# A change to a kernel

A Trainium2 kernel in Tile for eight cores. Each change is traced through the code before it is run; then its result is given, and at the end why.

## The inputs

From the reference program:

~~~python
kernel_name = 'mk_perceiver_d1_seqx_r8_755cec'
~~~

The reference program's inputs, by name, type and shape, before any split over the cores:

~~~text
x: bfloat16 [16, 64, 512]
ctx_4096: bfloat16 [16, 128, 512]
L0_xattn_Wq: bfloat16 [512, 4096]
L0_xattn_Wk: bfloat16 [512, 512]
L0_xattn_Wv: bfloat16 [512, 512]
L0_xattn_Wo: bfloat16 [4096, 512]
L0_attn_wq: bfloat16 [512, 512]
L0_attn_wk: bfloat16 [512, 512]
L0_attn_wv: bfloat16 [512, 512]
L0_attn_wo: bfloat16 [512, 512]
L0_ffn_router_weight: bfloat16 [64, 512]
L0_ffn_router_bias: bfloat16 [64]
L0_ffn_expert_bias: bfloat16 [64, 512]
~~~

## The kernel

This version passes the check below.

~~~python
import numpy as np
import ml_dtypes
import concourse.bass as bass
from concourse import mybir
from concourse.kernels.custom_comms.mesh import tile_mesh_allgather_device
BF = mybir.dt.bfloat16
F32 = mybir.dt.float32
ALU = mybir.AluOpType
ACTF = mybir.ActivationFunctionType
AX = mybir.AxisListType
NEG = -1.0e30
def input_shard_spec():
    return {
        "x": (("core_a", "core_b", "hbm"), None, None),
        "ctx_4096": (("core_a", "core_b", "hbm"), None, None),
    }
def _tables():
    inv = 1.0 / 10000.0 ** (np.arange(0, 16, 2).astype(np.float32) / 16)
    p = np.arange(128)
    t = np.arange(128) % 64
    f = inv[(p % 16) // 2][:, None] * t[None, :].astype(np.float32)
    cos = np.cos(f)
    sin = np.sin(f) * np.where(p % 2 == 0, -1.0, 1.0)[:, None]
    perm = np.zeros((128, 128), np.float32)
    perm[p, p ^ 1] = 1.0
    hm = (p[:, None] // 16 == np.arange(8)[None, :]).astype(np.float32)
    ident = np.eye(128, dtype=np.float32)
    q = np.arange(128) % 64
    k = np.arange(512) % 64
    cmask = np.where(k[None, :] <= q[:, None], 0.0, NEG)
    return np.concatenate([ident, perm, cos, sin, hm, cmask], 1).astype(ml_dtypes.bfloat16)
def kernel(tc, ins, outs):
    nc = tc.nc
    cb_d = nc.inline_tensor(_tables(), name="cbt")
    V, S, T, G = nc.vector, nc.scalar, nc.tensor, nc.gpsimd
    S.preload_act_table_set("natural_log_exp_and_others")
    with (
        tc.sbuf_pool(name="w", bufs=1) as wp,
        tc.sbuf_pool(name="wk", bufs=2) as kp,
        tc.sbuf_pool(name="st", bufs=4) as sp,
        tc.psum_pool(name="psy", bufs=1) as py,
    ):
        x = wp.tile([128, 512], BF, name="x")
        ctx = wp.tile([128, 2, 512], BF, name="ctx")
        idt = wp.tile([128, 128], BF, name="idt")
        cb = wp.tile([128, 904], BF, name="cb")
        wk = wp.tile([128, 4, 512], BF, name="wk")
        wv = wp.tile([128, 4, 512], BF, name="wv")
        wq = [[wp.tile([128, 4, 512], BF, name=f"wq{g}_{i}") for i in range(2)] for g in range(4)]
        wo = [[wp.tile([128, 4, 512], BF, name=f"wo{g}_{i}") for i in range(2)] for g in range(4)]
        wqr = ins["L0_xattn_Wq"].rearrange("(c p) n -> p c n", p=128)
        wor = ins["L0_xattn_Wo"].rearrange("(c p) n -> p c n", p=128)
        r4 = lambda n: ins[n].rearrange("(c p) n -> p c n", p=128)
        ld = nc.sync.dma_start
        ld(out=x[:], in_=ins["x"].rearrange("b s d -> (b s) d"))
        ld(out=idt[:], in_=cb_d[:, 0:128])
        ld(out=ctx[:], in_=ins["ctx_4096"].rearrange("b k d -> k b d"))
        ld(out=wv[:], in_=r4("L0_xattn_Wv"))
        ld(out=wk[:], in_=r4("L0_xattn_Wk"))
        for g in range(4):
            for i in range(2):
                o = g * 1024 + i * 512
                ld(out=wq[g][i][:], in_=wqr[:, :, o:o + 512])
        def ld_wo(g):
            for i in range(2):
                o = g * 8 + i * 4
                ld(out=wo[g][i][:], in_=wor[:, o:o + 4, :])
        ld_wo(0)
        ld_wo(1)
        aw = {}
        for n in ("wk", "wq"):
            aw[n] = wp.tile([128, 4, 512], BF, name="a" + n)
            ld(out=aw[n][:], in_=r4("L0_attn_" + n))
        ld_wo(2)
        ld_wo(3)
        rw = wp.tile([64, 512], BF, name="rw")
        rbB = wp.tile([128, 64], BF, name="rbB")
        eb = wp.tile([64, 512], BF, name="eb")
        ld(out=cb[:], in_=cb_d[:, 128:1032])
        ld(out=rw[:], in_=ins["L0_ffn_router_weight"][:, :])
        for n in ("wv", "wo"):
            aw[n] = wp.tile([128, 4, 512], BF, name="a" + n)
            ld(out=aw[n][:], in_=r4("L0_attn_" + n))
        ld(out=eb[:], in_=ins["L0_ffn_expert_bias"][:, :])
        ld(out=rbB[:], in_=ins["L0_ffn_router_bias"][:].unsqueeze(0).to_broadcast([128, 64]))
        ident = idt[:]
        perm = cb[:, 0:128]
        cosT = cb[:, 128:256]
        sinT = cb[:, 256:384]
        hm = cb[:, 384:392]
        cmask = cb[:, 392:904]
        epsc = wp.tile([128, 1], F32, name="epsc")
        V.memset(epsc[:], 1e-5)
        onep = wp.tile([128, 128], BF, name="onep")
        onem = wp.tile([128, 128], BF, name="onem")
        V.memset(onep[:], 1.0 / 512)
        V.memset(onem[:], -1.0 / 512)
        BUFS = {"a": 2, "s": 3, "pt": 1, "ot": 1, "m": 2, "t": 2, "z": 3}
        cur = [None]
        def bank(tag, shape, dt=F32, bufs=None):
            bufs = BUFS[tag]
            return cur[0].tile(shape, dt, tag=tag, name=tag, bufs=bufs)
        def ln_stats(src):
            st = sp.tile([128, 6], F32, name="bst")
            mv = sp.tile([128, 2], F32, name="mv")
            V.bn_stats(out=st[:], in_=src)
            V.bn_aggr(out=mv[:], in_=st[:])
            rstd = sp.tile([128, 1], F32, name="rstd")
            S.activation(rstd[:], mv[:, 1:2], ACTF.Ln, bias=epsc[:])
            S.activation(rstd[:], rstd[:], ACTF.Exp, scale=-0.5)
            return mv, rstd
        def ln_apply(out, src, mv, rstd):
            V.tensor_scalar(out, src, mv[:, 0:1], rstd[:], op0=ALU.subtract, op1=ALU.mult)
        def transpose4(dst_fn, src, tag="a"):
            pt = bank(tag, [128, 4, 128], BF)
            for c in range(4):
                T.transpose(pt[:, c, :], src[:, c * 128:(c + 1) * 128], ident)
            dst_fn(pt)
        NP = 6
        pbuf = [[wp.tile([128, 256], BF, name=f"pb{b}_{i}") for i in range(NP)] for b in range(2)]
        for i in range(NP):
            G.memset(pbuf[0][i][:, 192:256], 0.0)
            G.memset(pbuf[1][i][:, 0:64], 0.0)
        hsT = wp.tile([128, 4, 384], BF, name="hsT")
        xn = wp.tile([128, 512], BF, name="xn")
        vs = wp.tile([128, 3, 512], BF, name="vs")
        kt = wp.tile([128, 4, 384], BF, name="kt")
        y = py.tile([128, 4, 128], F32, name="y")
        sc = 1.0 / np.sqrt(128.0)
        qts, otss, pbs, ptsd = {}, {}, {}, {}
        pcount = [0, 0]
        def A(g, i):
            if i == 0:
                qts[g] = kp.tile([128, 2, 8, 64], BF, name="qt")
            ps = bank("a", [128, 4, 2, 64], bufs=1)
            for h in range(4):
                for c in range(4):
                    T.matmul(ps[:, h, :, :], wq[g][i][:, c, h * 128:(h + 1) * 128],
                             hsT[:, c, 128:256], start=(c == 0), stop=(c == 3))
            S.activation(qts[g][:, :, i * 4:(i + 1) * 4, :], ps[:].rearrange("p h b s -> p b h s"), ACTF.Copy, scale=sc)
        def B(u):
            g, b = divmod(u, 2)
            lo = 0 if b == 0 else 64
            pbs[u] = []
            for half in range(2):
                ss = bank("s", [128, 2, 192], bufs=4)
                for j in range(2):
                    hp = half * 2 + j
                    T.matmul(ss[:, j, :], qts[g][:, b, 2 * hp:2 * hp + 2, :], kt[:, g, b * 192:(b + 1) * 192], start=True, stop=True)
                nm = sp.tile([128, 2], F32, name="nm")
                V.tensor_reduce(nm[:], ss[:], axis=AX.X, op=ALU.max, negate=True)
                sm = sp.tile([128, 2], F32, name="sm")
                for j in range(2):
                    pb = pbuf[b][pcount[b] % NP]
                    pcount[b] += 1
                    pbs[u].append(pb)
                    S.activation(pb[:, lo:lo + 192], ss[:, j, :], ACTF.Exp, bias=nm[:, j:j + 1], scale=1.0,
                                 accum_out=sm[:, j:j + 1])
                rs = sp.tile([128, 2], F32, name="rs")
                V.reciprocal(rs[:], sm[:])
                for j in range(2):
                    pb = pbs[u][half * 2 + j]
                    V.tensor_scalar(pb[:, lo:lo + 192], pb[:, lo:lo + 192], rs[:, j:j + 1], None, op0=ALU.mult)
        def C(u):
            pt = bank("pt", [128, 2, 4, 128], BF, bufs=1)
            for hp in range(4):
                for blk in range(2):
                    T.transpose(pt[:, blk, hp, :], pbs[u][hp][:, blk * 128:(blk + 1) * 128], ident)
            ptsd[u] = kp.tile([128, 2, 512], BF, name="pts")
            V.tensor_copy(ptsd[u][:], pt[:].rearrange("p k j q -> p k (j q)"))
        def D(u):
            g, b = divmod(u, 2)
            if b == 0:
                otss[g] = kp.tile([128, 8, 2, 64], BF, name="ots")
            ot = bank("ot", [128, 8, 64], bufs=1)
            vi = (0, 1) if b == 0 else (1, 2)
            for blk in range(2):
                T.matmul(ot[:].rearrange("p h s -> p (h s)"), vs[:, vi[blk], g * 128:(g + 1) * 128], ptsd[u][:, blk, :],
                         start=(blk == 0), stop=(blk == 1))
            S.copy(otss[g][:, :, b, :], ot[:])
        def E0():
            for j in range(4):
                T.matmul(y[:, j, :], x[:, j * 128:(j + 1) * 128], ident, start=(j == 0), stop=False, skip_group_check=True)
        def E(g, i, js=range(4)):
            for j in js:
                for h in range(4):
                    T.matmul(y[:, j, :], wo[g][i][:, h, j * 128:(j + 1) * 128], otss[g][:, i * 4 + h, :, :], start=False,
                             stop=(g == 3 and i == 1 and h == 3), skip_group_check=True)
        with tc.psum_pool(name="psa", bufs=1) as pa, tc.manual_schedule(engines={mybir.EngineType.PE}):
            cur[0] = pa
            transpose4(lambda pt: V.tensor_copy(hsT[:, :, 0:128], pt[:]), ctx[:, 0, :], "s")
            transpose4(lambda pt: S.copy(hsT[:, :, 256:384], pt[:]), ctx[:, 1, :], "s")
            mv, rstd = ln_stats(x[:])
            ln_apply(xn[:], x[:], mv, rstd)
            transpose4(lambda pt: V.tensor_copy(hsT[:, :, 128:256], pt[:]), xn[:], "s")
            def VV(t):
                ps = bank("s", [128, 512])
                for c in range(4):
                    T.matmul(ps[:], hsT[:, c, t * 128:(t + 1) * 128], wv[:, c, :], start=(c == 0), stop=(c == 3))
                V.tensor_copy(vs[:, t, :], ps[:])
            VV(0)
            VV(2)
            VV(1)
            for g in range(4):
                ps = bank("s", [128, 512])
                for c in range(4):
                    T.matmul(ps[:, 0:384], wk[:, c, g * 128:(g + 1) * 128], hsT[:, c, :], start=(c == 0), stop=(c == 3))
                S.copy(kt[:, g, :], ps[:, 0:384])
            A(0, 0)
            A(0, 1)
            E0()
            for u in range(8):
                g, b = divmod(u, 2)
                B(u)
                if u >= 1:
                    C(u - 1)
                if g < 3:
                    A(g + 1, b)
                if u >= 3 and u < 6:
                    E((u - 3) // 2, (u - 3) % 2)
                if u == 7:
                    E(1, 1)
                if u >= 1:
                    D(u - 1)
            E(2, 0)
            C(7)
            E(2, 1)
            D(7)
            for j in range(4):
                E(3, 0, [j])
                E(3, 1, [j])
        vbd = wp.tile([128, 2, 16, 34], BF, name="vbd")
        G.memset(vbd[:], 0.0)
        G.memset(vbd[0:64, :, :, 32:33], 1.0)
        G.memset(vbd[64:128, :, :, 33:34], 1.0)
        wsum = {}
        for n in ("wk", "wq"):
            h0 = kp.tile([128, 512], F32, name="h0")
            h1 = kp.tile([128, 512], F32, name="h1")
            wsum[n] = wp.tile([128, 512], BF, name="ws" + n)
            G.tensor_tensor(h0[:], aw[n][:, 0, :], aw[n][:, 1, :], op=ALU.add)
            G.tensor_tensor(h1[:], aw[n][:, 2, :], aw[n][:, 3, :], op=ALU.add)
            G.tensor_tensor(wsum[n][:], h0[:], h1[:], op=ALU.add)
        BUFS.update({"kq": 2, "pm": 1, "s": 2, "pt": 1, "po": 1})
        with tc.psum_pool(name="psb", bufs=1, reuse_waits="tile") as pb_, tc.manual_schedule(engines={mybir.EngineType.PE}):
            cur[0] = pb_
            rst = sp.tile([64, 6], F32, name="rst")
            rmv = sp.tile([64, 2], F32, name="rmv")
            V.bn_stats(out=rst[:], in_=rw[:])
            V.bn_aggr(out=rmv[:], in_=rst[:])
            rwc = wp.tile([64, 512], BF, name="rwc")
            V.tensor_scalar(rwc[:], rw[:], rmv[:, 0:1], None, op0=ALU.subtract)
            rwT = wp.tile([128, 4, 64], BF, name="rwT")
            xT = wp.tile([128, 4, 128], BF, name="xT")
            sq = wp.tile([128, 4, 128], BF, name="sq")
            for j in range(4):
                if j % 2 == 0:
                    V.tensor_copy(xT[:, j, :], y[:, j, :])
                else:
                    S.copy(xT[:, j, :], y[:, j, :])
                V.tensor_tensor(sq[:, j, :], xT[:, j, :], xT[:, j, :], op=ALU.mult)
            kq = [bank("kq", [128, 2, 2, 128]) for _ in range(2)]
            def KQ(c, js, first=False, last=False):
                for i, n in enumerate(("wk", "wq")):
                    for j in js:
                        T.matmul(kq[c // 2][:, c % 2, i, :], aw[n][:, j, c * 128:(c + 1) * 128], xT[:, j, :],
                                 start=(j == 0 and i == 0 and c % 2 == 0), stop=False, skip_group_check=True)
            def KQm(c):
                for i, n in enumerate(("wk", "wq")):
                    T.matmul(kq[c // 2][:, c % 2, i, :], wsum[n][:, c * 128:(c + 1) * 128], nmB[:],
                             start=False, stop=True, skip_group_check=True)
            KQ(0, (0, 1, 2))
            KQ(1, (0, 1, 2))
            st = bank("pm", [128, 2, 128])
            for j in range(4):
                T.matmul(st[:, 0, :], onem[:], xT[:, j, :], start=(j == 0), stop=(j == 3))
            for j in range(4):
                T.matmul(st[:, 1, :], onep[:], sq[:, j, :], start=(j == 0), stop=(j == 3))
            nmB = wp.tile([128, 128], BF, name="nmB")
            S.copy(nmB[:], st[:, 0, :])
            msq = wp.tile([128, 128], F32, name="msq")
            V.tensor_tensor(msq[:], nmB[:], nmB[:], op=ALU.mult)
            var = wp.tile([128, 128], F32, name="var")
            V.tensor_tensor(var[:], st[:, 1, :], msq[:], op=ALU.subtract)
            V.tensor_scalar(var[:], var[:], 0.0, None, op0=ALU.max)
            S.activation(var[:], var[:], ACTF.Ln, bias=epsc[:])
            rsB = wp.tile([128, 128], BF, name="rsB")
            S.activation(rsB[:], var[:], ACTF.Exp, scale=-0.5)
            cosB = wp.tile([128, 128], BF, name="cosB")
            sinB = wp.tile([128, 128], BF, name="sinB")
            V.tensor_tensor(cosB[:], cosT, rsB[:], op=ALU.mult)
            V.tensor_tensor(sinB[:], sinT, rsB[:], op=ALU.mult)
            xs = wp.tile([128, 4, 128], BF, name="xs")
            b4 = lambda a: a.unsqueeze(1).to_broadcast([128, 4, 128])
            G.tensor_tensor(xs[:], xT[:], b4(nmB[:]), op=ALU.add)
            G.tensor_tensor(xs[:], xs[:], b4(rsB[:]), op=ALU.mult)
            KQ(0, (3,))
            KQ(1, (3,))
            KQ(2, range(4))
            KQ(3, range(4))
            rot = wp.tile([128, 4, 2, 128], BF, name="rot")
            ke = wp.tile([128, 4, 2, 8, 64], BF, name="ke")
            raws = [None] * 4
            b2 = lambda a: a.unsqueeze(1).to_broadcast([128, 2, 128])
            def evac_raw(c):
                raws[c] = kp.tile([128, 2, 128], BF, name="raw", bufs=4)
                S.copy(raws[c][:], kq[c // 2][:, c % 2])
            def perm_rope(c):
                pp = bank("pm", [128, 2, 128])
                T.matmul(pp[:].rearrange("p a t -> p (a t)"), perm, raws[c][:].rearrange("p a t -> p (a t)"), start=True, stop=True)
                t1 = kp.tile([128, 2, 128], BF, name="t1")
                t2 = kp.tile([128, 2, 128], BF, name="t2")
                V.tensor_tensor(t1[:], raws[c][:], b2(cosB[:]), op=ALU.mult)
                V.tensor_tensor(t2[:], pp[:], b2(sinB[:]), op=ALU.mult)
                V.tensor_tensor(rot[:, c], t1[:], t2[:], op=ALU.add)
                for b in range(2):
                    G.tensor_tensor(ke[:, c, b], rot[:, c, 0, b * 64:(b + 1) * 64].unsqueeze(1).to_broadcast([128, 8, 64]),
                                    hm.unsqueeze(2).to_broadcast([128, 8, 64]), op=ALU.mult)
            ss, ps_, on = {}, {}, {}
            onT = wp.tile([128, 4, 128], BF, name="onT")
            def M(c):
                ss[c] = bank("s", [128, 8, 64])
                T.matmul(ss[c][:].rearrange("p h k -> p (h k)"), ident, cmask, start=True, stop=False, skip_group_check=True)
            def SC(c):
                for b in range(2):
                    T.matmul(ss[c][b * 64:(b + 1) * 64].rearrange("p h k -> p (h k)"), rot[:, c, 1, b * 64:(b + 1) * 64],
                             ke[:, c, b].rearrange("p h k -> p (h k)"), start=False, stop=False, skip_group_check=True)
            def N(c):
                nm = sp.tile([128, 8], BF, name="nm8")
                V.tensor_reduce(nm[:], ss[c][:], axis=AX.X, op=ALU.max, negate=True)
                T.matmul(ss[c][:], ident, nm[:].unsqueeze(2).to_broadcast([128, 8, 64]), start=False, stop=True, skip_group_check=True)
                p = kp.tile([128, 4, 128], BF, name="p")
                S.activation(p[:].rearrange("p c k -> p (c k)"), ss[c][:].rearrange("p h k -> p (h k)"), ACTF.Exp, scale=0.25)
                ps_[c] = p
            def TP(c):
                pt = bank("pt", [128, 4, 128], BF)
                for r in range(4):
                    T.transpose(pt[:, r, :], ps_[c][:, r, :], ident)
                pT = kp.tile([128, 4, 128], BF, name="pT")
                S.copy(pT[:], pt[:])
                ps_[c] = pT
            def PV(c):
                po = bank("po", [128, 4, 34])
                for r in range(4):
                    for b in range(2):
                        T.matmul(po[b * 64:(b + 1) * 64, r, :], ps_[c][:, r, b * 64:(b + 1) * 64], vbd[:, b, c * 4 + r, :],
                                 start=True, stop=True)
                rs = sp.tile([128, 4, 2], F32, name="rs8")
                V.reciprocal(rs[:], po[:, :, 32:34])
                on[c] = kp.tile([128, 4, 2, 16], BF, name="on")
                V.tensor_tensor(on[c][:], po[:, :, 0:32].rearrange("p c (t d) -> p c t d", t=2),
                                rs[:].unsqueeze(3).to_broadcast([128, 4, 2, 16]), op=ALU.mult)
            def OT(c):
                pt2 = bank("pt", [128, 128], BF)
                T.transpose(pt2[:], on[c][:].rearrange("p c t d -> p (c t d)"), ident)
                V.tensor_copy(onT[:, c, :], pt2[:])
            def R0():
                T.matmul(y[:].rearrange("p j t -> p (j t)"), ident, xT[:].rearrange("p j t -> p (j t)"), start=True, stop=False,
                         skip_group_check=True)
                for j in range(4):
                    T.matmul(x2[:, j * 128:(j + 1) * 128], xT[:, j, :], ident, start=(j == 0), stop=False, skip_group_check=True)
            def W(c):
                T.matmul(x2[:], onT[:, c, :], aw["wo"][:, c, :], start=False, stop=(c == 3), skip_group_check=True)
                for j in range(4):
                    T.matmul(y[:, j, :], aw["wo"][:, c, j * 128:(j + 1) * 128], onT[:, c, :], start=False, stop=(c == 3),
                             skip_group_check=True)
            def VV2():
                ps = bank("kq", [128, 512])
                for j in range(4):
                    T.matmul(ps[:], xs[:, j, :], aw["wv"][:, j, :], start=(j == 0), stop=(j == 3))
                pv = ps[:].rearrange("p (j t d) -> p j t d", t=2, d=16)
                for b in range(2):
                    for t in range(2):
                        S.copy(vbd[t * 64:(t + 1) * 64, b, :, t * 16:(t + 1) * 16], pv[b * 64:(b + 1) * 64, :, t, :])
            for c in range(4):
                KQm(c)
                evac_raw(c)
            pr = bank("pt", [128, 4, 64], BF)
            for c in range(4):
                T.transpose(pr[:, c, :], rwc[:, c * 128:(c + 1) * 128], ident[0:64, 0:64])
            S.copy(rwT[:], pr[:])
            perm_rope(0)
            M(0)
            perm_rope(1)
            M(1)
            SC(0)
            perm_rope(2)
            VV2()
            N(0)
            SC(1)
            perm_rope(3)
            x2 = bank("kq", [128, 512])
            R0()
            N(1)
            TP(0)
            M(2)
            SC(2)
            PV(0)
            TP(1)
            N(2)
            M(3)
            SC(3)
            OT(0)
            PV(1)
            W(0)
            N(3)
            TP(2)
            OT(1)
            PV(2)
            W(1)
            TP(3)
            OT(2)
            PV(3)
            W(2)
            OT(3)
            W(3)
            st6 = sp.tile([128, 6], F32, name="bst")
            mv = sp.tile([128, 2], F32, name="mv")
            V.bn_stats(out=st6[:], in_=x2[:])
            V.bn_aggr(out=mv[:], in_=st6[:])
            rstd = sp.tile([128, 1], F32, name="rstd")
            S.activation(rstd[:], mv[:, 1:2], ACTF.Ln, bias=epsc[:])
            S.activation(rstd[:], rstd[:], ACTF.Exp, scale=-0.5)
            x2T = wp.tile([128, 4, 128], BF, name="x2T")
            for j in range(4):
                S.copy(x2T[:, j, :], y[:, j, :])
            lg = bank("s", [128, 64])
            for j in range(4):
                T.matmul(lg[:], x2T[:, j, :], rwT[:, j, :], start=(j == 0), stop=(j == 3))
            lgn = wp.tile([128, 64], F32, name="lgn")
            V.scalar_tensor_tensor(lgn[:], lg[:], rstd[:], rbB[:], op0=ALU.mult, op1=ALU.add)
            m8 = sp.tile([128, 8], F32, name="m8")
            V.max(out=m8[:], in_=lgn[:])
            nm = sp.tile([128, 1], F32, name="nmr")
            V.tensor_scalar(nm[:], m8[:, 0:1], -1.0, None, op0=ALU.mult)
            e = wp.tile([128, 64], F32, name="e")
            se = sp.tile([128, 1], F32, name="se")
            S.activation(e[:], lgn[:], ACTF.Exp, bias=nm[:], accum_out=se[:])
            rep = wp.tile([128, 64], F32, name="rep")
            V.match_replace(out=rep[:], in_to_replace=m8[:], in_values=lgn[:], imm_value=-3.0e38)
            wd = wp.tile([128, 64], BF, name="wd")
            ws = sp.tile([128, 1], F32, name="ws")
            V.scalar_tensor_tensor(wd[:], rep[:], -3.0e38, e[:], op0=ALU.is_equal, op1=ALU.mult, accum_out=ws[:])
            pw = bank("pt", [64, 128], BF)
            T.transpose(pw[:], wd[:], ident)
            wdT = wp.tile([64, 128], BF, name="wdT")
            V.tensor_copy(wdT[:], pw[:])
            rse = sp.tile([128, 1], F32, name="rse")
            V.reciprocal(rse[:], se[:])
            a = sp.tile([128, 1], F32, name="a")
            V.scalar_tensor_tensor(a[:], ws[:], rse[:], rstd[:], op0=ALU.mult, op1=ALU.mult)
            bb = sp.tile([128, 1], F32, name="bb")
            V.scalar_tensor_tensor(bb[:], mv[:, 0:1], -1.0, a[:], op0=ALU.mult, op1=ALU.mult)
            a1 = sp.tile([128, 1], F32, name="a1")
            V.tensor_scalar(a1[:], a[:], 1.0, None, op0=ALU.add)
            t = wp.tile([128, 512], F32, name="t")
            S.activation(t[:], x2[:], ACTF.Identity, scale=a1[:], bias=bb[:])
            pm = bank("po", [128, 512])
            T.matmul(pm[:], wdT[:], eb[:], start=True, stop=True)
            fin = wp.tile([128, 512], BF, name="fin")
            V.scalar_tensor_tensor(fin[:], pm[:], rse[:], t[:], op0=ALU.mult, op1=ALU.add)
        every = wp.tile([128, 8, 512], BF, name="every")
        tile_mesh_allgather_device(tc, every[:], fin[:], "R p f -> S p R f", replica_groups=[list(range(8))])
        nc.sync.dma_start(out=outs[0].rearrange("(r b) s d -> (b s) r d", r=8), in_=every[:])
~~~

## The check

Each version is built for the chip and then run in the instruction-level simulator with its race detector on. The run must end, and the outputs must be finite and agree with the reference within bounds. A version can fail by a data race, a semaphore race, a deadlock, NaN or inf, wrong values, a read of memory that it has not written, or a refusal by the build. The simulator fills memory that was never written with NaN and refuses most reads of bytes that still belong to an earlier tile. Tile gives a tile its slot at its first write; tiles of one tag take their slots in the order in which the code first writes them, while other ready work may be reordered; a deadlock over slots is found when the kernel is built.

## Change 1, to the kernel above

~~~diff
--- before.py
+++ after.py
@@ -23,12 +23,12 @@
     sin = np.sin(f) * np.where(p % 2 == 0, -1.0, 1.0)[:, None]
     perm = np.zeros((128, 128), np.float32)
     perm[p, p ^ 1] = 1.0
-    hm = (p[:, None] // 16 == np.arange(8)[None, :]).astype(np.float32)
+    opar = np.concatenate([np.tile((p // 16) % 2 == t, (128, 1)) for t in range(2)], 1).astype(np.float32)
     ident = np.eye(128, dtype=np.float32)
     q = np.arange(128) % 64
     k = np.arange(512) % 64
     cmask = np.where(k[None, :] <= q[:, None], 0.0, NEG)
-    return np.concatenate([ident, perm, cos, sin, hm, cmask], 1).astype(ml_dtypes.bfloat16)
+    return np.concatenate([ident, perm, cos, sin, opar, cmask], 1).astype(ml_dtypes.bfloat16)
 def kernel(tc, ins, outs):
     nc = tc.nc
     cb_d = nc.inline_tensor(_tables(), name="cbt")
@@ -43,7 +43,7 @@
         x = wp.tile([128, 512], BF, name="x")
         ctx = wp.tile([128, 2, 512], BF, name="ctx")
         idt = wp.tile([128, 128], BF, name="idt")
-        cb = wp.tile([128, 904], BF, name="cb")
+        cb = wp.tile([128, 1152], BF, name="cb")
         wk = wp.tile([128, 4, 512], BF, name="wk")
         wv = wp.tile([128, 4, 512], BF, name="wv")
         wq = [[wp.tile([128, 4, 512], BF, name=f"wq{g}_{i}") for i in range(2)] for g in range(4)]
@@ -76,26 +76,27 @@
         rw = wp.tile([64, 512], BF, name="rw")
         rbB = wp.tile([128, 64], BF, name="rbB")
         eb = wp.tile([64, 512], BF, name="eb")
-        ld(out=cb[:], in_=cb_d[:, 128:1032])
+        ld(out=cb[:], in_=cb_d[:, 128:1280])
         ld(out=rw[:], in_=ins["L0_ffn_router_weight"][:, :])
         for n in ("wv", "wo"):
             aw[n] = wp.tile([128, 4, 512], BF, name="a" + n)
-            ld(out=aw[n][:], in_=r4("L0_attn_" + n))
+        ld(out=aw["wv"][:], in_=r4("L0_attn_wv"))
+        for c in range(4):
+            ld(out=aw["wo"][c * 32:(c + 1) * 32, :, :],
+               in_=ins["L0_attn_wo"][c * 128:(c + 1) * 128, :].rearrange("(r q) n -> q r n", q=32))
         ld(out=eb[:], in_=ins["L0_ffn_expert_bias"][:, :])
         ld(out=rbB[:], in_=ins["L0_ffn_router_bias"][:].unsqueeze(0).to_broadcast([128, 64]))
         ident = idt[:]
         perm = cb[:, 0:128]
         cosT = cb[:, 128:256]
         sinT = cb[:, 256:384]
-        hm = cb[:, 384:392]
-        cmask = cb[:, 392:904]
+        opar = cb[:, 384:640]
+        cmask = cb[:, 640:1152]
         epsc = wp.tile([128, 1], F32, name="epsc")
         V.memset(epsc[:], 1e-5)
-        onep = wp.tile([128, 128], BF, name="onep")
         onem = wp.tile([128, 128], BF, name="onem")
-        V.memset(onep[:], 1.0 / 512)
         V.memset(onem[:], -1.0 / 512)
-        BUFS = {"a": 2, "s": 3, "pt": 1, "ot": 1, "m": 2, "t": 2, "z": 3}
+        BUFS = {"a": 2, "s": 2, "pt": 1, "ot": 1, "m": 2, "t": 2, "z": 3}
         cur = [None]
         def bank(tag, shape, dt=F32, bufs=None):
             bufs = BUFS[tag]
@@ -125,7 +126,8 @@
         xn = wp.tile([128, 512], BF, name="xn")
         vs = wp.tile([128, 3, 512], BF, name="vs")
         kt = wp.tile([128, 4, 384], BF, name="kt")
-        y = py.tile([128, 4, 128], F32, name="y")
+        ys = [py.tile([128, 2, 128], F32, name=f"y{i}") for i in range(2)]
+        yj = lambda j: ys[j // 2][:, j % 2, :]
         sc = 1.0 / np.sqrt(128.0)
         qts, otss, pbs, ptsd = {}, {}, {}, {}
         pcount = [0, 0]
@@ -143,7 +145,7 @@
             lo = 0 if b == 0 else 64
             pbs[u] = []
             for half in range(2):
-                ss = bank("s", [128, 2, 192], bufs=4)
+                ss = bank("s", [128, 2, 192])
                 for j in range(2):
                     hp = half * 2 + j
                     T.matmul(ss[:, j, :], qts[g][:, b, 2 * hp:2 * hp + 2, :], kt[:, g, b * 192:(b + 1) * 192], start=True, stop=True)
@@ -180,11 +182,11 @@
             S.copy(otss[g][:, :, b, :], ot[:])
         def E0():
             for j in range(4):
-                T.matmul(y[:, j, :], x[:, j * 128:(j + 1) * 128], ident, start=(j == 0), stop=False, skip_group_check=True)
+                T.matmul(yj(j), x[:, j * 128:(j + 1) * 128], ident, start=(j % 2 == 0), stop=False, skip_group_check=True)
         def E(g, i, js=range(4)):
             for j in js:
                 for h in range(4):
-                    T.matmul(y[:, j, :], wo[g][i][:, h, j * 128:(j + 1) * 128], otss[g][:, i * 4 + h, :, :], start=False,
+                    T.matmul(yj(j), wo[g][i][:, h, j * 128:(j + 1) * 128], otss[g][:, i * 4 + h, :, :], start=False,
                              stop=(g == 3 and i == 1 and h == 3), skip_group_check=True)
         with tc.psum_pool(name="psa", bufs=1) as pa, tc.manual_schedule(engines={mybir.EngineType.PE}):
             cur[0] = pa
@@ -226,22 +228,24 @@
             C(7)
             E(2, 1)
             D(7)
-            for j in range(4):
-                E(3, 0, [j])
-                E(3, 1, [j])
-        vbd = wp.tile([128, 2, 16, 34], BF, name="vbd")
+            for js in ((0, 1), (2, 3)):
+                E(3, 0, js)
+                E(3, 1, js)
+        vbd = wp.tile([128, 2, 16, 32], BF, name="vbd")
         G.memset(vbd[:], 0.0)
-        G.memset(vbd[0:64, :, :, 32:33], 1.0)
-        G.memset(vbd[64:128, :, :, 33:34], 1.0)
+        onesbd = wp.tile([128, 32], BF, name="onesbd")
+        G.memset(onesbd[:], 0.0)
+        G.memset(onesbd[0:64, 0:16], 1.0)
+        G.memset(onesbd[64:128, 16:32], 1.0)
         wsum = {}
-        for n in ("wk", "wq"):
+        for n in ("wk", "wq", "wv"):
             h0 = kp.tile([128, 512], F32, name="h0")
             h1 = kp.tile([128, 512], F32, name="h1")
             wsum[n] = wp.tile([128, 512], BF, name="ws" + n)
             G.tensor_tensor(h0[:], aw[n][:, 0, :], aw[n][:, 1, :], op=ALU.add)
             G.tensor_tensor(h1[:], aw[n][:, 2, :], aw[n][:, 3, :], op=ALU.add)
             G.tensor_tensor(wsum[n][:], h0[:], h1[:], op=ALU.add)
-        BUFS.update({"kq": 2, "pm": 1, "s": 2, "pt": 1, "po": 1})
+        BUFS.update({"kq": 2, "pm": 1, "s": 3, "x2": 1})
         with tc.psum_pool(name="psb", bufs=1, reuse_waits="tile") as pb_, tc.manual_schedule(engines={mybir.EngineType.PE}):
             cur[0] = pb_
             rst = sp.tile([64, 6], F32, name="rst")
@@ -252,178 +256,159 @@
             V.tensor_scalar(rwc[:], rw[:], rmv[:, 0:1], None, op0=ALU.subtract)
             rwT = wp.tile([128, 4, 64], BF, name="rwT")
             xT = wp.tile([128, 4, 128], BF, name="xT")
-            sq = wp.tile([128, 4, 128], BF, name="sq")
+            for h in range(2):
+                S.copy(xT[:, 2 * h:2 * h + 2, :], ys[h][:])
+            kq = {n: bank("kq", [128, 4, 128]) for n in ("wk", "wq")}
+            def KQ(n, cs, js):
+                for c in cs:
+                    for j in js:
+                        T.matmul(kq[n][:, c, :], aw[n][:, j, c * 128:(c + 1) * 128], xT[:, j, :],
+                                 start=(j == 0 and c == 0), stop=False, skip_group_check=True)
+            def KQm(n):
+                for c in range(4):
+                    T.matmul(kq[n][:, c, :], wsum[n][:, c * 128:(c + 1) * 128], nmB[:], start=False, stop=True, skip_group_check=True)
+            KQ("wk", range(4), (0, 1))
+            mb = bank("pm", [128, 128])
             for j in range(4):
-                if j % 2 == 0:
-                    V.tensor_copy(xT[:, j, :], y[:, j, :])
-                else:
-                    S.copy(xT[:, j, :], y[:, j, :])
-                V.tensor_tensor(sq[:, j, :], xT[:, j, :], xT[:, j, :], op=ALU.mult)
-            kq = [bank("kq", [128, 2, 2, 128]) for _ in range(2)]
-            def KQ(c, js, first=False, last=False):
-                for i, n in enumerate(("wk", "wq")):
-                    for j in js:
-                        T.matmul(kq[c // 2][:, c % 2, i, :], aw[n][:, j, c * 128:(c + 1) * 128], xT[:, j, :],
-                                 start=(j == 0 and i == 0 and c % 2 == 0), stop=False, skip_group_check=True)
-            def KQm(c):
-                for i, n in enumerate(("wk", "wq")):
-                    T.matmul(kq[c // 2][:, c % 2, i, :], wsum[n][:, c * 128:(c + 1) * 128], nmB[:],
-                             start=False, stop=True, skip_group_check=True)
-            KQ(0, (0, 1, 2))
-            KQ(1, (0, 1, 2))
-            st = bank("pm", [128, 2, 128])
+                T.matmul(mb[:], onem[:], xT[:, j, :], start=(j == 0), stop=(j == 3))
+            nmB = wp.tile([128, 128], BF, name="nmB")
+            S.copy(nmB[:], mb[:])
+            x2 = bank("x2", [128, 512])
             for j in range(4):
-                T.matmul(st[:, 0, :], onem[:], xT[:, j, :], start=(j == 0), stop=(j == 3))
-            for j in range(4):
-                T.matmul(st[:, 1, :], onep[:], sq[:, j, :], start=(j == 0), stop=(j == 3))
-            nmB = wp.tile([128, 128], BF, name="nmB")
-            S.copy(nmB[:], st[:, 0, :])
-            msq = wp.tile([128, 128], F32, name="msq")
-            V.tensor_tensor(msq[:], nmB[:], nmB[:], op=ALU.mult)
-            var = wp.tile([128, 128], F32, name="var")
-            V.tensor_tensor(var[:], st[:, 1, :], msq[:], op=ALU.subtract)
-            V.tensor_scalar(var[:], var[:], 0.0, None, op0=ALU.max)
-            S.activation(var[:], var[:], ACTF.Ln, bias=epsc[:])
-            rsB = wp.tile([128, 128], BF, name="rsB")
-            S.activation(rsB[:], var[:], ACTF.Exp, scale=-0.5)
-            cosB = wp.tile([128, 128], BF, name="cosB")
-            sinB = wp.tile([128, 128], BF, name="sinB")
-            V.tensor_tensor(cosB[:], cosT, rsB[:], op=ALU.mult)
-            V.tensor_tensor(sinB[:], sinT, rsB[:], op=ALU.mult)
-            xs = wp.tile([128, 4, 128], BF, name="xs")
-            b4 = lambda a: a.unsqueeze(1).to_broadcast([128, 4, 128])
-            G.tensor_tensor(xs[:], xT[:], b4(nmB[:]), op=ALU.add)
-            G.tensor_tensor(xs[:], xs[:], b4(rsB[:]), op=ALU.mult)
-            KQ(0, (3,))
-            KQ(1, (3,))
-            KQ(2, range(4))
-            KQ(3, range(4))
-            rot = wp.tile([128, 4, 2, 128], BF, name="rot")
-            ke = wp.tile([128, 4, 2, 8, 64], BF, name="ke")
-            raws = [None] * 4
+                T.matmul(x2[:, j * 128:(j + 1) * 128], xT[:, j, :], ident, start=(j == 0), stop=False, skip_group_check=True)
+            mv, rstd = ln_stats(x2[:])
+            rs4 = sp.tile([128, 1], F32, name="rs4")
+            G.tensor_scalar(rs4[:], rstd[:], 0.25, None, op0=ALU.mult)
+            drs = wp.tile([128, 128], BF, name="drs")
+            V.tensor_scalar(drs[:], ident, rstd[:], None, op0=ALU.mult)
+            KQ("wk", range(4), (2, 3))
+            KQm("wk")
+            raw = {n: wp.tile([128, 4, 128], BF, name="raw" + n) for n in ("wk", "wq")}
+            rot = {n: wp.tile([128, 4, 128], BF, name="rot" + n) for n in ("wk", "wq")}
+            ke = wp.tile([128, 4, 2, 128], BF, name="ke")
+            rsP = wp.tile([128, 2, 128], BF, name="rsP")
             b2 = lambda a: a.unsqueeze(1).to_broadcast([128, 2, 128])
-            def evac_raw(c):
-                raws[c] = kp.tile([128, 2, 128], BF, name="raw", bufs=4)
-                S.copy(raws[c][:], kq[c // 2][:, c % 2])
-            def perm_rope(c):
-                pp = bank("pm", [128, 2, 128])
-                T.matmul(pp[:].rearrange("p a t -> p (a t)"), perm, raws[c][:].rearrange("p a t -> p (a t)"), start=True, stop=True)
+            def evac_raw(n):
+                for h in range(2):
+                    S.copy(raw[n][:, 2 * h:2 * h + 2, :], kq[n][:, 2 * h:2 * h + 2, :])
+            def perm_rope(n, h, pool, viaact):
+                sl = slice(2 * h, 2 * h + 2)
+                pp = bank("s", [128, 2, 128])
+                T.matmul(pp[:].rearrange("p a t -> p (a t)"), perm, raw[n][:, sl].rearrange("p a t -> p (a t)"), start=True, stop=True)
                 t1 = kp.tile([128, 2, 128], BF, name="t1")
                 t2 = kp.tile([128, 2, 128], BF, name="t2")
-                V.tensor_tensor(t1[:], raws[c][:], b2(cosB[:]), op=ALU.mult)
-                V.tensor_tensor(t2[:], pp[:], b2(sinB[:]), op=ALU.mult)
-                V.tensor_tensor(rot[:, c], t1[:], t2[:], op=ALU.add)
-                for b in range(2):
-                    G.tensor_tensor(ke[:, c, b], rot[:, c, 0, b * 64:(b + 1) * 64].unsqueeze(1).to_broadcast([128, 8, 64]),
-                                    hm.unsqueeze(2).to_broadcast([128, 8, 64]), op=ALU.mult)
-            ss, ps_, on = {}, {}, {}
-            onT = wp.tile([128, 4, 128], BF, name="onT")
-            def M(c):
-                ss[c] = bank("s", [128, 8, 64])
-                T.matmul(ss[c][:].rearrange("p h k -> p (h k)"), ident, cmask, start=True, stop=False, skip_group_check=True)
-            def SC(c):
-                for b in range(2):
-                    T.matmul(ss[c][b * 64:(b + 1) * 64].rearrange("p h k -> p (h k)"), rot[:, c, 1, b * 64:(b + 1) * 64],
-                             ke[:, c, b].rearrange("p h k -> p (h k)"), start=False, stop=False, skip_group_check=True)
-            def N(c):
-                nm = sp.tile([128, 8], BF, name="nm8")
-                V.tensor_reduce(nm[:], ss[c][:], axis=AX.X, op=ALU.max, negate=True)
-                T.matmul(ss[c][:], ident, nm[:].unsqueeze(2).to_broadcast([128, 8, 64]), start=False, stop=True, skip_group_check=True)
-                p = kp.tile([128, 4, 128], BF, name="p")
-                S.activation(p[:].rearrange("p c k -> p (c k)"), ss[c][:].rearrange("p h k -> p (h k)"), ACTF.Exp, scale=0.25)
-                ps_[c] = p
-            def TP(c):
-                pt = bank("pt", [128, 4, 128], BF)
-                for r in range(4):
-                    T.transpose(pt[:, r, :], ps_[c][:, r, :], ident)
-                pT = kp.tile([128, 4, 128], BF, name="pT")
-                S.copy(pT[:], pt[:])
-                ps_[c] = pT
-            def PV(c):
-                po = bank("po", [128, 4, 34])
-                for r in range(4):
-                    for b in range(2):
-                        T.matmul(po[b * 64:(b + 1) * 64, r, :], ps_[c][:, r, b * 64:(b + 1) * 64], vbd[:, b, c * 4 + r, :],
-                                 start=True, stop=True)
-                rs = sp.tile([128, 4, 2], F32, name="rs8")
-                V.reciprocal(rs[:], po[:, :, 32:34])
-                on[c] = kp.tile([128, 4, 2, 16], BF, name="on")
-                V.tensor_tensor(on[c][:], po[:, :, 0:32].rearrange("p c (t d) -> p c t d", t=2),
-                                rs[:].unsqueeze(3).to_broadcast([128, 4, 2, 16]), op=ALU.mult)
-            def OT(c):
-                pt2 = bank("pt", [128, 128], BF)
-                T.transpose(pt2[:], on[c][:].rearrange("p c t d -> p (c t d)"), ident)
-                V.tensor_copy(onT[:, c, :], pt2[:])
-            def R0():
-                T.matmul(y[:].rearrange("p j t -> p (j t)"), ident, xT[:].rearrange("p j t -> p (j t)"), start=True, stop=False,
-                         skip_group_check=True)
-                for j in range(4):
-                    T.matmul(x2[:, j * 128:(j + 1) * 128], xT[:, j, :], ident, start=(j == 0), stop=False, skip_group_check=True)
-            def W(c):
-                T.matmul(x2[:], onT[:, c, :], aw["wo"][:, c, :], start=False, stop=(c == 3), skip_group_check=True)
-                for j in range(4):
-                    T.matmul(y[:, j, :], aw["wo"][:, c, j * 128:(j + 1) * 128], onT[:, c, :], start=False, stop=(c == 3),
-                             skip_group_check=True)
-            def VV2():
-                ps = bank("kq", [128, 512])
-                for j in range(4):
-                    T.matmul(ps[:], xs[:, j, :], aw["wv"][:, j, :], start=(j == 0), stop=(j == 3))
-                pv = ps[:].rearrange("p (j t d) -> p j t d", t=2, d=16)
-                for b in range(2):
-                    for t in range(2):
-                        S.copy(vbd[t * 64:(t + 1) * 64, b, :, t * 16:(t + 1) * 16], pv[b * 64:(b + 1) * 64, :, t, :])
-            for c in range(4):
-                KQm(c)
-                evac_raw(c)
-            pr = bank("pt", [128, 4, 64], BF)
+                (G if pool else V).tensor_tensor(t1[:], raw[n][:, sl], b2(cosT), op=ALU.mult)
+                if viaact:
+                    sw = kp.tile([128, 2, 128], BF, name="sw")
+                    S.copy(sw[:], pp[:])
+                    V.tensor_tensor(t2[:], sw[:], b2(sinT), op=ALU.mult)
+                else:
+                    V.tensor_tensor(t2[:], pp[:], b2(sinT), op=ALU.mult)
+                V.tensor_tensor(rot[n][:, sl], t1[:], t2[:], op=ALU.add)
+            def keys(h):
+                sl = slice(2 * h, 2 * h + 2)
+                V.tensor_tensor(ke[:, sl], rot["wk"][:, sl].unsqueeze(2).to_broadcast([128, 2, 2, 128]),
+                                rsP[:].unsqueeze(1).to_broadcast([128, 2, 2, 128]), op=ALU.mult)
+            evac_raw("wk")
+            KQ("wq", (0, 1), range(4))
+            perm_rope("wk", 0, False, False)
+            KQ("wq", (2, 3), range(4))
+            KQm("wq")
+            evac_raw("wq")
+            perm_rope("wk", 1, False, True)
+            rp = bank("pm", [128, 2, 128])
+            for t in range(2):
+                T.matmul(rp[:, t, :], opar[:, t * 128:(t + 1) * 128], drs[:], start=True, stop=True)
+            S.copy(rsP[:], rp[:])
+            keys(0)
+            pv_ = bank("kq", [128, 512])
+            for j in range(4):
+                T.matmul(pv_[:], xT[:, j, :], aw["wv"][:, j, :], start=(j == 0), stop=False)
+            T.matmul(pv_[:], nmB[:], wsum["wv"][:], start=False, stop=True)
+            perm_rope("wq", 0, True, True)
+            keys(1)
+            perm_rope("wq", 1, True, True)
+            pv = pv_[:].rearrange("p (j t d) -> p j t d", t=2, d=16)
+            for b in range(2):
+                for t in range(2):
+                    S.activation(vbd[t * 64:(t + 1) * 64, b, :, t * 16:(t + 1) * 16], pv[b * 64:(b + 1) * 64, :, t, :],
+                                 ACTF.Copy, scale=rstd[b * 64:(b + 1) * 64, :])
+            pr = bank("pm", [128, 4, 64], BF)
             for c in range(4):
                 T.transpose(pr[:, c, :], rwc[:, c * 128:(c + 1) * 128], ident[0:64, 0:64])
             S.copy(rwT[:], pr[:])
-            perm_rope(0)
+            ss, ps_ = {}, {}
+            onT = wp.tile([128, 4, 128], BF, name="onT")
+            def M(r):
+                ss[r] = bank("s", [128, 8, 64])
+                T.matmul(ss[r][:].rearrange("p h k -> p (h k)"), ident, cmask, start=True, stop=False, skip_group_check=True)
+            def SC(r):
+                for c in range(4):
+                    for b in range(2):
+                        T.matmul(ss[r][b * 64:(b + 1) * 64, 2 * c:2 * c + 2, :], rot["wq"][32 * r:32 * r + 32, c, b * 64:(b + 1) * 64],
+                                 ke[32 * r:32 * r + 32, c, :, b * 64:(b + 1) * 64], start=False, stop=False, skip_group_check=True)
+            def N(r):
+                nm = sp.tile([128, 8], BF, name="nm8")
+                V.tensor_reduce(nm[:], ss[r][:], axis=AX.X, op=ALU.max, negate=True)
+                T.matmul(ss[r][:], ident, nm[:].unsqueeze(2).to_broadcast([128, 8, 64]), start=False, stop=True, skip_group_check=True)
+                p = kp.tile([128, 4, 128], BF, name="p")
+                S.activation(p[:].rearrange("p c k -> p (c k)"), ss[r][:].rearrange("p h k -> p (h k)"), ACTF.Exp, scale=rs4[:])
+                ps_[r] = p
+            def TP(r):
+                pt = bank("kq", [128, 4, 128], BF)
+                for c in range(4):
+                    T.transpose(pt[:, c, :], ps_[r][:, c, :], ident)
+                pT = kp.tile([128, 4, 128], BF, name="pT")
+                S.copy(pT[:], pt[:])
+                ps_[r] = pT
+            def PV(r):
+                po = bank("kq", [128, 2, 128])
+                for c in range(4):
+                    T.matmul(po[c * 32:(c + 1) * 32, 1, :], onesbd[:], ps_[r][:, c, :], start=True, stop=True)
+                    for b in range(2):
+                        T.matmul(po[c * 32:(c + 1) * 32, 0, b * 64:(b + 1) * 64], vbd[:, b, c * 4 + r, :],
+                                 ps_[r][:, c, b * 64:(b + 1) * 64], start=True, stop=True)
+                rs = kp.tile([128, 128], F32, name="rs8")
+                V.reciprocal(rs[:], po[:, 1, :])
+                V.tensor_tensor(onT[:, r, :], po[:, 0, :], rs[:], op=ALU.mult)
+            def R0():
+                for h in range(2):
+                    T.matmul(ys[h][:].rearrange("p j t -> p (j t)"), ident, xT[:, 2 * h:2 * h + 2].rearrange("p j t -> p (j t)"),
+                             start=True, stop=False, skip_group_check=True)
+            def W(r):
+                T.matmul(x2[:], onT[:, r, :], aw["wo"][:, r, :], start=False, stop=(r == 3), skip_group_check=True)
+                for j in range(4):
+                    T.matmul(yj(j), aw["wo"][:, r, j * 128:(j + 1) * 128], onT[:, r, :], start=False, stop=(r == 3),
+                             skip_group_check=True)
             M(0)
-            perm_rope(1)
             M(1)
+            M(2)
             SC(0)
-            perm_rope(2)
-            VV2()
+            SC(1)
+            SC(2)
             N(0)
-            SC(1)
-            perm_rope(3)
-            x2 = bank("kq", [128, 512])
             R0()
+            M(3)
             N(1)
+            SC(3)
             TP(0)
-            M(2)
-            SC(2)
+            N(2)
             PV(0)
             TP(1)
-            N(2)
-            M(3)
-            SC(3)
-            OT(0)
+            N(3)
             PV(1)
             W(0)
-            N(3)
             TP(2)
-            OT(1)
             PV(2)
             W(1)
             TP(3)
-            OT(2)
+            W(2)
             PV(3)
-            W(2)
-            OT(3)
             W(3)
-            st6 = sp.tile([128, 6], F32, name="bst")
-            mv = sp.tile([128, 2], F32, name="mv")
-            V.bn_stats(out=st6[:], in_=x2[:])
-            V.bn_aggr(out=mv[:], in_=st6[:])
-            rstd = sp.tile([128, 1], F32, name="rstd")
-            S.activation(rstd[:], mv[:, 1:2], ACTF.Ln, bias=epsc[:])
-            S.activation(rstd[:], rstd[:], ACTF.Exp, scale=-0.5)
+            mv, rstd = ln_stats(x2[:])
             x2T = wp.tile([128, 4, 128], BF, name="x2T")
-            for j in range(4):
-                S.copy(x2T[:, j, :], y[:, j, :])
+            for h in range(2):
+                S.copy(x2T[:, 2 * h:2 * h + 2, :], ys[h][:])
             lg = bank("s", [128, 64])
             for j in range(4):
                 T.matmul(lg[:], x2T[:, j, :], rwT[:, j, :], start=(j == 0), stop=(j == 3))
@@ -438,27 +423,26 @@
             S.activation(e[:], lgn[:], ACTF.Exp, bias=nm[:], accum_out=se[:])
             rep = wp.tile([128, 64], F32, name="rep")
             V.match_replace(out=rep[:], in_to_replace=m8[:], in_values=lgn[:], imm_value=-3.0e38)
+            nb = sp.tile([128, 1], F32, name="nb")
+            V.scalar_tensor_tensor(nb[:], mv[:, 0:1], -1.0, rstd[:], op0=ALU.mult, op1=ALU.mult)
+            xc = wp.tile([128, 512], BF, name="xc")
+            S.activation(xc[:], x2[:], ACTF.Identity, scale=rstd[:], bias=nb[:])
             wd = wp.tile([128, 64], BF, name="wd")
             ws = sp.tile([128, 1], F32, name="ws")
             V.scalar_tensor_tensor(wd[:], rep[:], -3.0e38, e[:], op0=ALU.is_equal, op1=ALU.mult, accum_out=ws[:])
-            pw = bank("pt", [64, 128], BF)
-            T.transpose(pw[:], wd[:], ident)
+            rse = sp.tile([128, 1], F32, name="rse")
+            V.reciprocal(rse[:], se[:])
+            dse = wp.tile([128, 128], BF, name="dse")
+            V.tensor_scalar(dse[:], ident, rse[:], None, op0=ALU.mult)
+            pw = bank("pm", [64, 128])
+            T.matmul(pw[:], wd[:], dse[:], start=True, stop=True)
             wdT = wp.tile([64, 128], BF, name="wdT")
             V.tensor_copy(wdT[:], pw[:])
-            rse = sp.tile([128, 1], F32, name="rse")
-            V.reciprocal(rse[:], se[:])
-            a = sp.tile([128, 1], F32, name="a")
-            V.scalar_tensor_tensor(a[:], ws[:], rse[:], rstd[:], op0=ALU.mult, op1=ALU.mult)
-            bb = sp.tile([128, 1], F32, name="bb")
-            V.scalar_tensor_tensor(bb[:], mv[:, 0:1], -1.0, a[:], op0=ALU.mult, op1=ALU.mult)
-            a1 = sp.tile([128, 1], F32, name="a1")
-            V.tensor_scalar(a1[:], a[:], 1.0, None, op0=ALU.add)
-            t = wp.tile([128, 512], F32, name="t")
-            S.activation(t[:], x2[:], ACTF.Identity, scale=a1[:], bias=bb[:])
-            pm = bank("po", [128, 512])
-            T.matmul(pm[:], wdT[:], eb[:], start=True, stop=True)
+            wsn = sp.tile([128, 1], F32, name="wsn")
+            V.tensor_tensor(wsn[:], ws[:], rse[:], op=ALU.mult)
+            T.matmul(x2[:], wdT[:], eb[:], start=False, stop=True, skip_group_check=True)
             fin = wp.tile([128, 512], BF, name="fin")
-            V.scalar_tensor_tensor(fin[:], pm[:], rse[:], t[:], op0=ALU.mult, op1=ALU.add)
+            V.scalar_tensor_tensor(fin[:], xc[:], wsn[:], x2[:], op0=ALU.mult, op1=ALU.add)
         every = wp.tile([128, 8, 512], BF, name="every")
         tile_mesh_allgather_device(tc, every[:], fin[:], "R p f -> S p R f", replica_groups=[list(range(8))])
         nc.sync.dma_start(out=outs[0].rearrange("(r b) s d -> (b s) r d", r=8), in_=every[:])
~~~

### Trace

1. The hunks, in order.
 - `_tables`: `hm` (8 columns) becomes `opar` (256 columns). `cb` grows to 1152 columns.
 - Loads: `aw["wv"]` is loaded whole, and `aw["wo"]` by four DMAs into 32-partition slices.
 - `onep` is dropped. `BUFS["s"]` goes from 3 to 2 in the first phase.
 - `y` becomes `ys`, two PSUM tiles [128,2,128] F32, reached through `yj`.
 - `E0` and `E` write through `yj`, with `start=(j % 2 == 0)`, and the last `E` loop runs in pairs.
 - `vbd` is 32 wide, `onesbd` is new, and `wsum` gains `"wv"`.
 - `BUFS.update({"kq": 2, "pm": 1, "s": 3, "x2": 1})` replaces the second pool's tags.
 - The second phase is rewritten: statistics from `x2`, `drs`, `rsP`, per-r scores with K=32 slices, transposed PV.
 - The tail adds `xc`, `dse`, `wsn`, and a matmul into `x2` with `start=False`.

2. Constants. The widths are 128 + 128 + 128 + 256 + 512 = 1152, and `cb_d[:, 128:1280]` is 1152 columns. The slices 0:128, 128:256, 256:384, 384:640 and 640:1152 tile it. Each `opar` block has rows equal to the column parity test, so `opar.T @ drs` gives parity(m)==t times rstd[n]. The tables agree.

3. `wo` loads. Slice c takes rows c*128 to c*128+127 as "(r q) n -> q r n" with q=32, which is r=4. Partition c*32+q, index r, therefore holds channel c*128+r*32+q. `PV` writes `po[c * 32:(c + 1) * 32, 0, ...]` from `vbd[:, b, c * 4 + r, :]`, which is 32-channel block c*4+r, the same channel. All 128 partitions are written by the four loads before `W(0)`. This closes.

4. PSUM in the first phase. Does it still fit after `y` was split? `py` has bufs=1 and two tiles with distinct names `y0` and `y1`, each 2*128*4 = 1024 bytes. Each of these PSUM tiles is padded to one 2 KiB bank, so `psy` holds two banks. `bank` overwrites its `bufs` argument by `bufs = BUFS[tag]`, so the `bufs=1` and `bufs=4` at the calls never counted. The tags used are `a` 2, `s` 2, `pt` 1 and `ot` 1, six banks. The sum is 2 + 6 = 8, and the Trainium skill's PSUM page gives 8 banks per partition. It fits with none spare; the cut of `s` from 3 to 2 pays for the second `y` bank.

5. Accumulation in `ys`. `E0` issues starts at j=0 and j=2. On the PSUM page a start clears the bits of the whole bank over the written quadrants. With one bank per `ys` tile, j=0 clears `y0`'s bank, j=1 overwrites its own columns, j=2 clears `y1`'s bank, and j=3 overwrites. If both tiles lay in one bank, the j=2 start would clear the bits of columns 0 to 255, and the first `E` write there would overwrite the residual. So the change needs two banks as well, which agrees with the padding.

6. PSUM in the second phase. `psa` has closed but `psy` is still open, since `ys` is copied at the start, written by `R0` and read for `x2T`. The tags used are:
 - `kq` = 2: `kq` for both names, then `pv_`, `pt`, `po`.
 - `pm` = 1: `mb`, `rp`, `pr`, `pw`.
 - `s` = 3: `pp`, `ss`, `lg`.
 - `x2` = 1.

 That is 2 + 1 + 3 + 1 = 7 banks. With `y0` and `y1` the total is 9 banks, or 18 KiB against 16 KiB per partition.

7. Can the ninth bank be avoided? The old second phase had `kq` 2, `pm` 1, `s` 2, `pt` 1 and `po` 1, which is 7, plus one `y` bank: exactly 8. The new one keeps 7 and adds a bank to `psy`. Could a tag use fewer slots than its count? `kq` has two tiles live together, and `s` has `M(0)`, `M(1)`, `M(2)` with three `ss` tiles live before `N(0)`. `x2` lives to the final `scalar_tensor_tensor`. `psa`'s unused tags do not enter. Could small tiles be packed? By raw bytes the phase needs 2 (`ys`) + 4 + 1 + 6 + 2 = 15 KiB, which would fit only if padding to banks were absent, and step 5 shows that `ys` in one bank would break the sums. `reuse_waits="tile"` concerns reuse of the closed pool's space; it does not free `ys`. The shortage stands: at the second pool, seven banks are asked for where six remain.

8. Remaining places, projections. `KQ("wk", ...)` starts only at c=0, j=0; the other columns find clear bits and overwrite, and `KQm` adds the mean term after `nmB` is copied. `pv_` takes the `wk` slot, whose readers are the copies in `evac_raw("wk")`, issued earlier.

9. Statistics and scores. `ln_stats(x2[:])` reads after the identity matmuls; a synchronised read inside an open group is allowed on the PSUM page. `drs` and `rs4` come from `rstd`. `SC(r)` reads partitions 32r of both operands, which match, and each `ss[r]` bank sees one row tile plus the full-array mask and max matmuls. Do two row tiles share a bank concurrently? Different r go to different `s` slots, so no. `M(3)` waits for the slot of `ss[0]`, released by the Exp of `N(0)`, issued before `M(3)`; no cycle.

10. PV. `po` holds disjoint columns with start on each matmul; no group needs adding later, so cleared bits do no harm. `onesbd` is 1 on keys 0-63 for columns 0-15 and on 64-127 for 16-31, the row sums per head. `vbd` off-blocks are zero from `G.memset(vbd[:], 0.0)`.

11. Tail. `xc` reads `x2` before the matmul that adds `wdT` times `eb`; the bits in `x2` are set, so it accumulates. `fin` is x2 + experts/se + xc*ws/se, the same formula as before. `pw` is 64 partitions of F32, and `wdT` copies it to BF. No fault there.

12. Weighing. The arithmetic and ordering traced in steps 2, 3 and 8 to 11 hold. The one fault is the bank total of step 6, which is independent of schedule and met during the build, before any instruction runs. The forecast is that the build refuses the kernel for lack of PSUM: nine banks against eight. The remaining doubt is whether allocation pads every tile to a bank as described.

Verdict before the run: the build refuses it (chance of passing: 7 in 100).

### Result

The version was refused by the build.

~~~text
ValueError: Not enough space for pool "psb" with 14 kb per partition, max_allocated=0 in MemoryType.PSUM. There was 6 banks left
Pool allocated at kernel.py:280
~~~

## Trying a fix

Steps 6 and 7 found this: the message's 14 kb for "psb" is their seven banks, and its 6 banks left are what `ys` leaves. A repair must shed one bank; giving the `pm` tiles tag `s` keeps split `ys` and three live `ss`.

~~~diff
--- before.py
+++ after.py
@@ -246,5 +246,5 @@
             G.tensor_tensor(h1[:], aw[n][:, 2, :], aw[n][:, 3, :], op=ALU.add)
             G.tensor_tensor(wsum[n][:], h0[:], h1[:], op=ALU.add)
-        BUFS.update({"kq": 2, "pm": 1, "s": 3, "x2": 1})
+        BUFS.update({"kq": 2, "s": 3, "x2": 1})
         with tc.psum_pool(name="psb", bufs=1, reuse_waits="tile") as pb_, tc.manual_schedule(engines={mybir.EngineType.PE}):
             cur[0] = pb_
@@ -269,5 +269,5 @@
                     T.matmul(kq[n][:, c, :], wsum[n][:, c * 128:(c + 1) * 128], nmB[:], start=False, stop=True, skip_group_check=True)
             KQ("wk", range(4), (0, 1))
-            mb = bank("pm", [128, 128])
+            mb = bank("s", [128, 128])
             for j in range(4):
                 T.matmul(mb[:], onem[:], xT[:, j, :], start=(j == 0), stop=(j == 3))
@@ -317,5 +317,5 @@
             evac_raw("wq")
             perm_rope("wk", 1, False, True)
-            rp = bank("pm", [128, 2, 128])
+            rp = bank("s", [128, 2, 128])
             for t in range(2):
                 T.matmul(rp[:, t, :], opar[:, t * 128:(t + 1) * 128], drs[:], start=True, stop=True)
@@ -334,5 +334,5 @@
                     S.activation(vbd[t * 64:(t + 1) * 64, b, :, t * 16:(t + 1) * 16], pv[b * 64:(b + 1) * 64, :, t, :],
                                  ACTF.Copy, scale=rstd[b * 64:(b + 1) * 64, :])
-            pr = bank("pm", [128, 4, 64], BF)
+            pr = bank("s", [128, 4, 64], BF)
             for c in range(4):
                 T.transpose(pr[:, c, :], rwc[:, c * 128:(c + 1) * 128], ident[0:64, 0:64])
@@ -435,5 +435,5 @@
             dse = wp.tile([128, 128], BF, name="dse")
             V.tensor_scalar(dse[:], ident, rse[:], None, op0=ALU.mult)
-            pw = bank("pm", [64, 128])
+            pw = bank("s", [64, 128])
             T.matmul(pw[:], wd[:], dse[:], start=True, stop=True)
             wdT = wp.tile([64, 128], BF, name="wdT")
~~~

The second pool now asks for 2 + 3 + 1 = 6 banks, and with `y0` and `y1` the total is 8. The new risk is a slot cycle in `s`: `mb`, `rp` and `pr` are each evacuated without needing a later `s` tile, so `M(0)` to `M(2)` can take all three slots, and `pw` follows `lg`. What remains is a second fault in the rewritten phase that the refusal hid. Chance of passing: 77 in 100.

The patched version passed the check.

The run confirms that the second phase fits once `psb` asks for six banks, and that four more tiles in `s` neither deadlock nor spoil the values; the patched version was not run on a chip. The patch cures the fault and keeps the split `ys`. It gives up the separate slot of `mb`, `rp`, `pr` and `pw`, which now wait in turn with `pp`, `ss` and `lg`. No other place needs mending.

## Why change 1 failed

The deciding rule is that Tile pads a PSUM tile to a whole bank. A tile of half a bank therefore costs as much as a full one, and an outer pool keeps its banks for as long as it is open.

Before the change, one `y` tile filled exactly one bank and stood beside the same number of banks in `psb`, so the phase just fitted in eight.

On a chip. The build refuses this version, so no program exists and nothing reaches a chip.

The trace in hindsight. The forecast was right. Step 6 decided it by adding `psb` to the still open `psy`, and step 7 held that no tag's count could simply be lowered; the patched version moves the tiles of one tag into another instead. Step 7's raw total of 15 KiB stands on a recount. One sentence of step 9, "Different r go to different `s` slots", is false as written: four `ss` tiles pass through three slots, so one slot is used again, by `ss[3]` after `ss[0]` as that step goes on to say. The two are not live together, so its conclusion stands and the forecast did not turn on it. Step 7's "`kq` has two tiles live together" is no reason for needing two slots: a tile takes its slot at its first write, and in code order `evac_raw("wk")` makes the last reads of the `wk` tile before `KQ("wq", (0, 1), range(4))` first writes the other. Read from the code and not run, the later `kq` tiles are also each evacuated without needing a later one, so that count could be lowered to one at the price of waits. The bank total of the version as written is unchanged by this. In step 1, `start=(j % 2 == 0)` belongs to `E0` alone; `E` keeps `start=False`. The result settles step 12's doubt about padding: unpadded, the two `ys` tiles would have taken one bank's worth of bytes and left seven. Steps 8 to 11 found no second fault; the patched version keeps their arithmetic, changes only the tag of four tiles, and passed.

To carry over. When a PSUM tile of one bank in an outer, still open pool is split in two, count each half as a whole bank and, where every tile fits in one bank, add the tag counts of every pool nested in it against eight banks, for each phase separately.
